# A change to a kernel

A Trainium2 kernel in Tile for eight cores. Each change is traced through the code before it is run; then its result is given, and at the end why.

## The inputs

From the reference program:

~~~python
kernel_name = 'mk_seq_preln_d1_jaxref_r8_f2696e'
_drawn_inputs = setup_float32
def setup_float32(seed: int=0):
    np.random.seed(seed)
    _w = jnp.asarray
    def _L0_attn_setup():
        import jax, jax.numpy as jnp
        import numpy as np
        NUM_HEADS = 16
        HIDDEN = 128
        HEAD = HIDDEN // NUM_HEADS
        key = jax.random.key(0)
        k1, k2 = jax.random.split(key)
        embeddings = jax.random.normal(k1, (4, 256, HIDDEN), dtype=jnp.float32)
        w_qkv = jax.random.normal(k2, (HIDDEN, 3 * HIDDEN), dtype=jnp.float32) * (1.0 / np.sqrt(HIDDEN))
        return {'embeddings': embeddings, 'w_qkv': w_qkv}
    _L0_attn_in = _L0_attn_setup()
    def _L0_ffn_setup():
        import jax, jax.numpy as jnp
        import numpy as np
        EPS = 1e-09
        key = jax.random.key(0)
        k1, k2, k3, k4 = jax.random.split(key, 4)
        B, T, H, D, E = (2, 256, 128, 128, 8)
        x = jax.random.normal(k1, (B, T, H), dtype=jnp.float32)
        gate_w = jax.random.normal(k2, (E, H), dtype=jnp.float32) * 0.02
        gate_up_proj = jax.random.normal(k3, (E, H, 2 * D), dtype=jnp.float32) * 0.02
        down_proj = jax.random.normal(k4, (E, D, H), dtype=jnp.float32) * 0.02
        return {'x': x, 'gate_w': gate_w, 'gate_up_proj': gate_up_proj, 'down_proj': down_proj}
    _L0_ffn_in = _L0_ffn_setup()
    _d = {'L0_attn_embeddings': _L0_attn_in['embeddings'], 'L0_attn_w_qkv': _L0_attn_in['w_qkv'], 'L0_ffn_gate_w': _L0_ffn_in['gate_w'], 'L0_ffn_gate_up_proj': _L0_ffn_in['gate_up_proj'], 'L0_ffn_down_proj': _L0_ffn_in['down_proj']}
    _x0 = _d['L0_attn_embeddings']
    _d['L0_attn_embeddings'] = jax.random.normal(jax.random.fold_in(jax.random.key(0), 1), (16, 512, 128), dtype=_x0.dtype)
    del _x0
    return _d
def setup_float32(seed=0):
    import zlib
    import numpy as np
    out = dict(_drawn_inputs(seed))
    spreads = {}
    factors = {'L0_ffn_gate_w': 8.0, 'L0_ffn_gate_up_proj': 8.0, 'L0_ffn_down_proj': 8.0}
    for name, (base, spread) in spreads.items():
        noise = np.random.default_rng([zlib.crc32(name.encode()), seed]).standard_normal(out[name].shape)
        drawn = base * np.exp(spread * noise) if base else spread * noise
        out[name] = jnp.asarray(drawn.astype(out[name].dtype))
    for name, factor in factors.items():
        out[name] = (out[name] * factor).astype(out[name].dtype)
    return out
def setup_inputs():
    return {k: jnp.asarray(v).astype(jnp.bfloat16) for k, v in setup_float32(0).items()}
~~~

## The kernel

This version passes the check below.

~~~python
import math
import concourse.bass as bass
from concourse import mybir
from concourse.masks import make_identity
F32 = mybir.dt.float32
BF16 = mybir.dt.bfloat16
ACT = mybir.ActivationFunctionType
ALU = mybir.AluOpType
AX = mybir.AxisListType
ENG = mybir.EngineType
NCORE = 8
H = 16
D = 8
HID = 128
NE = 8
SCALE = 1.0 / math.sqrt(128.0)
GROUPS = [list(range(8))]
F2MAX = 40.0
EPS = 1e-9
BLOCKS = [(0, 0, 2), (0, 2, 2), (1, 0, 2), (1, 2, 2)]
def input_shard_spec():
    return {"L0_attn_embeddings": (("core_a", "core_b", "hbm"), None, None)}
def kernel(tc, ins, outs):
    nc = tc.nc
    x_d = ins["L0_attn_embeddings"]
    w_d = ins["L0_attn_w_qkv"]
    gw_d = ins["L0_ffn_gate_w"]
    gu_d = ins["L0_ffn_gate_up_proj"]
    dp_d = ins["L0_ffn_down_proj"]
    out_d = outs[0]
    PSUM = bass.MemoryType.PSUM
    DRAM = bass.MemoryType.DRAM
    with (
        tc.tile_pool(name="const", bufs=1) as cp,
        tc.tile_pool(name="work", bufs=2) as wp,
        tc.tile_pool(name="pt", bufs=5) as pp,
        tc.tile_pool(name="dr", bufs=2, space=DRAM) as drp,
        tc.tile_pool(name="ps_s", bufs=2, space=PSUM) as ps_s,
        tc.tile_pool(name="ps_f", bufs=2, space=PSUM) as ps_f,
        tc.tile_pool(name="ps_o", bufs=1, space=PSUM) as ps_o,
        tc.tile_pool(name="ps_m", bufs=1, space=PSUM) as ps_m,
    ):
        x_sb = cp.tile([128, 2, 4, HID], BF16, name="x_sb")
        xr = x_d.rearrange("b (p t) h -> p b t h", t=4)
        nc.sync.dma_start(out=x_sb[:, 0], in_=xr[:, 0])
        w_sb = cp.tile([128, 384], BF16, name="w_sb")
        nc.scalar.dma_start(out=w_sb[:], in_=w_d[:, :])
        nc.sync.dma_start(out=x_sb[:, 1], in_=xr[:, 1])
        gw_sb = cp.tile([NE, HID], BF16, name="gw_sb")
        nc.sync.dma_start(out=gw_sb[:], in_=gw_d[:, :])
        gu_sb = cp.tile([128, NE, 256], BF16, name="gu_sb")
        nc.sync.dma_start(out=gu_sb[:], in_=gu_d.rearrange("e h q -> h e q"))
        dp_sb = cp.tile([128, NE, HID], BF16, name="dp_sb")
        nc.sync.dma_start(out=dp_sb[:], in_=dp_d.rearrange("e q h -> q e h"))
        warm = cp.tile([128, 512], BF16, name="warm")
        epsb = cp.tile([128, 1], F32, name="epsb")
        epsq = cp.tile([128, 1], F32, name="epsq")
        thr = cp.tile([1, 1], F32, name="thr")
        nhalf = cp.tile([128, 8], F32, name="nhalf")
        vaug = cp.tile([128, 2, 4, H, 9], BF16, name="vaug")
        vsafe = cp.tile([128, 2, 4, H, 9], BF16, name="vsafe")
        idb = cp.tile([128, 128], BF16, name="idb")
        idf = cp.tile([128, 128], F32, name="idf")
        mask = cp.tile([128, H], F32, name="mask")
        bd = cp.tile([128, H, D], F32, name="bd")
        xres = cp.tile([128, 2, 4, HID], F32, name="xres")
        nc.vector.memset(warm[:], 0.0)
        nc.vector.memset(epsb[:], 1e-5)
        nc.vector.memset(thr[:], -F2MAX)
        nc.vector.memset(nhalf[:], -0.5)
        nc.vector.memset(vaug[:, :, :, :, 8:9], 1.0)
        def head_select(t, pat):
            nc.gpsimd.memset(t, 1.0)
            nc.gpsimd.affine_select(
                out=t, in_=t, compare_op=ALU.is_ge, fill=0.0, base=0,
                pattern=[[-8, H]] + pat, channel_multiplier=1,
            )
            nc.gpsimd.affine_select(
                out=t, in_=t, compare_op=ALU.is_ge, fill=0.0, base=7,
                pattern=[[8, H]] + pat, channel_multiplier=-1,
            )
        head_select(mask[:], [])
        head_select(bd[:], [[0, D]])
        make_identity(nc, idb[:])
        nc.gpsimd.tensor_copy(xres[:, 0], x_sb[:, 0])
        nc.gpsimd.tensor_copy(xres[:, 1], x_sb[:, 1])
        kT = [cp.tile([128, 512], BF16, name=f"kT{b}") for b in range(2)]
        qT = [cp.tile([128, 512], BF16, name=f"qT{b}") for b in range(2)]
        qm = [[cp.tile([128, 512], BF16, name=f"qm{b}_{h}") for h in range(H)] for b in range(2)]
        xnT = [cp.tile([128, 512], BF16, name=f"xnT{b}") for b in range(2)]
        gwT = cp.tile([128, NE], F32, name="gwT")
        def warm_pe(n):
            for _ in range(n):
                wps = ps_s.tile([128, 512], F32, name="wps", tag="s")
                nc.tensor.matmul(wps[:], warm[:, 0:128], warm[:], start=True, stop=True)
        def guard_gram():
            gp = ps_f.tile([128, 2, 128], F32, name="gp", tag="f")
            for i in range(2):
                wi = w_sb[:, i * 128 : (i + 1) * 128]
                nc.tensor.matmul(gp[:, i], wi, wi, start=True, stop=True)
            g0 = wp.tile([128, 128], F32, name="g0")
            nc.scalar.copy(g0[:], gp[:, 0])
            return gp, g0
        def guard_norms(gp, g0):
            g1 = wp.tile([128, 128], F32, name="g1")
            nc.vector.tensor_tensor(out=g1[:], in0=g0[:], in1=gp[:, 1], op=ALU.mult)
            g2 = wp.tile([128, 128], F32, name="g2")
            gr = wp.tile([128, 1], F32, name="gr")
            nc.vector.scalar_tensor_tensor(
                out=g2[:], in0=g1[:], scalar=1.0, in1=bd[:].rearrange("p h d -> p (h d)"),
                op0=ALU.mult, op1=ALU.mult, accum_out=gr[:],
            )
            fp = ps_f.tile([1, H], F32, name="fp", tag="f")
            nc.tensor.matmul(fp[:], gr[:], mask[:], start=True, stop=True)
            return fp
        def guard_flag(fp):
            scr = wp.tile([1, H], F32, name="scr")
            flag = wp.tile([1, 1], F32, name="flag")
            nc.scalar.activation(scr[:], fp[:], ACT.Relu, bias=thr[:], accum_out=flag[:])
            return flag
        def safe_attention():
            sp = wp
            xnTs = cp.tile([128, 2, 512], BF16, name="xnTs")
            kTs = cp.tile([128, 2, 512], BF16, name="kTs")
            qTs = cp.tile([128, 2, 512], BF16, name="qTs")
            att = cp.tile([128, 2, 4, HID], F32, name="att")
            nc.gpsimd.memset(vsafe[:], 1.0)
            for b in range(2):
                for t in range(4):
                    xt = x_sb[:, b, t, :]
                    junk = sp.tile([128, HID], F32, name="junk")
                    xc = sp.tile([128, HID], F32, name="xc")
                    nm = sp.tile([128, 1], F32, name="nm")
                    var = sp.tile([128, 1], F32, name="var")
                    xn = sp.tile([128, HID], BF16, name="xns")
                    nc.scalar.activation(junk[:], xt, ACT.Copy, scale=-1.0 / HID, accum_out=nm[:])
                    nc.scalar.activation(xc[:], xt, ACT.Identity, bias=nm[:])
                    nc.scalar.activation(
                        junk[:], xc[:], ACT.Square, scale=1.0 / math.sqrt(HID), accum_out=var[:]
                    )
                    nc.gpsimd.tensor_scalar(var[:], var[:], 1e-5, None, op0=ALU.add)
                    nc.gpsimd.tensor_tensor(out=var[:], in0=var[:], in1=nhalf[:, 0:1], op=ALU.pow)
                    nc.gpsimd.tensor_scalar(xn[:], xc[:], var[:, 0:1], None, op0=ALU.mult)
                    tp = ps_m.tile([128, 128], BF16, name="tps", tag="m")
                    nc.tensor.transpose(tp[:], xn[:], idb[:])
                    nc.scalar.copy(xnTs[:, b, t * 128 : (t + 1) * 128], tp[:])
                for dst, c0 in ((qTs, 0), (kTs, 128)):
                    pr = ps_f.tile([128, 512], F32, name="prs", tag="f")
                    nc.tensor.matmul(
                        pr[:], w_sb[:, c0 : c0 + 128], xnTs[:, b, :], start=True, stop=True
                    )
                    nc.scalar.copy(dst[:, b, :], pr[:])
                vp = ps_f.tile([128, 4, H, D], F32, name="vps", tag="f")
                for t in range(4):
                    nc.tensor.matmul(
                        vp[:, t], xnTs[:, b, t * 128 : (t + 1) * 128], w_sb[:, 256:384],
                        start=True, stop=True,
                    )
                nc.scalar.copy(vsafe[:, b, :, :, 0:8], vp[:])
            with tc.For_i(0, H, 1) as h:
                for b in range(2):
                    qh = sp.tile([128, 512], BF16, name="qhs")
                    mh = sp.tile([128, 1], F32, name="mhs")
                    vh = sp.tile([128, 4, 9], BF16, name="vhs")
                    oh = sp.tile([128, 4, D], F32, name="ohs")
                    nc.gpsimd.tensor_copy(mh[:], mask[:, bass.ds(h, 1)])
                    nc.gpsimd.tensor_copy(vh[:], vsafe[:, b, :, bass.ds(h, 1), :])
                    nc.gpsimd.tensor_scalar(qh[:], qTs[:, b, :], mh[:, 0:1], None, op0=ALU.mult)
                    for t in range(4):
                        s_ps = ps_f.tile([128, 512], F32, name="sps", tag="f")
                        nc.tensor.matmul(
                            s_ps[:], qh[:, t * 128 : (t + 1) * 128], kTs[:, b, :],
                            start=True, stop=True,
                        )
                        sc = sp.tile([128, 512], F32, name="scs")
                        nc.scalar.mul(sc[:], s_ps[:], SCALE)
                        ng = sp.tile([128, 1], F32, name="ngs")
                        nc.vector.tensor_reduce(out=ng[:], in_=sc[:], op=ALU.max, axis=AX.X)
                        nc.vector.tensor_scalar(ng[:], ng[:], -1.0, None, op0=ALU.mult)
                        p = sp.tile([128, 512], BF16, name="pss")
                        nc.scalar.activation(p[:], sc[:], ACT.Exp, bias=ng[:])
                        tp = ps_m.tile([128, 512], BF16, name="tps", tag="m")
                        for kc in range(4):
                            ks = slice(kc * 128, (kc + 1) * 128)
                            nc.tensor.transpose(tp[:, ks], p[:, ks], idb[:])
                        pT = sp.tile([128, 512], BF16, name="pTs")
                        nc.scalar.copy(pT[:], tp[:])
                        op = ps_o.tile([128, 9], F32, name="ops", tag="o")
                        for kc in range(4):
                            nc.tensor.matmul(
                                op[:], pT[:, kc * 128 : (kc + 1) * 128], vh[:, kc, :],
                                start=(kc == 0), stop=(kc == 3),
                            )
                        dr = sp.tile([128, 1], F32, name="drs")
                        nc.vector.reciprocal(dr[:], op[:, 8:9])
                        nc.vector.tensor_scalar(
                            oh[:, t, :], op[:, 0:8], dr[:, 0:1], None, op0=ALU.mult
                        )
                    nc.gpsimd.tensor_copy(
                        att[:, b].rearrange("p t (h d) -> p t h d", d=D)[:, :, bass.ds(h, 1), :],
                        oh[:].unsqueeze(2),
                    )
            nc.gpsimd.tensor_tensor(out=xres[:], in0=xres[:], in1=att[:], op=ALU.add)
            nc.gpsimd.memset(w_sb[:], 0.0)
        def ln_stats(src, nt):
            st = wp.tile([128, nt, 6], F32, name=f"st{nt}")
            mv = wp.tile([128, nt, 2], F32, name=f"mv{nt}")
            for t in range(nt):
                nc.vector.bn_stats(st[:, t, :], src[:, t, :])
            for t in range(nt):
                nc.vector.bn_aggr(mv[:, t, :], st[:, t, :])
            return mv
        def ln_rstd_pool(mv, nt):
            rs = wp.tile([128, nt], F32, name=f"rs{nt}")
            nc.gpsimd.tensor_scalar(rs[:], mv[:, :, 1], 1e-5, None, op0=ALU.add)
            nc.gpsimd.tensor_tensor(out=rs[:], in0=rs[:], in1=nhalf[:, :nt], op=ALU.pow)
            return rs
        def ln_rstd_act(mv, nt):
            rs = wp.tile([128, nt], F32, name=f"rs{nt}")
            nc.scalar.activation(rs[:], mv[:, :, 1], ACT.Sqrt, bias=epsb[:])
            nc.vector.reciprocal(rs[:], rs[:])
            return rs
        def ln_apply(xn, src, mv, rs, t, eng):
            eng.tensor_scalar(
                xn, src, mv[:, t, 0:1], rs[:, t : t + 1], op0=ALU.subtract, op1=ALU.mult
            )
        class StageA:
            def __init__(self, b):
                self.b = b
            def stats(self):
                self.mv = ln_stats(x_sb[:, self.b], 4)
            def rstd(self):
                self.rs = (ln_rstd_act if self.b == 0 else ln_rstd_pool)(self.mv, 4)
            def apply(self):
                self.xn = wp.tile([128, 4, HID], BF16, name="xn")
                for t in (0, 2, 1, 3) if self.b == 0 else range(4):
                    ln_apply(
                        self.xn[:, t, :], x_sb[:, self.b, t, :], self.mv, self.rs, t,
                        nc.gpsimd if self.b == 0 and t >= 2 else nc.vector,
                    )
            def trans(self):
                tp = ps_m.tile([128, 512], BF16, name="tp", tag="m")
                for t in range(4):
                    nc.tensor.transpose(tp[:, t * 128 : (t + 1) * 128], self.xn[:, t, :], idb[:])
                self.tp = tp
            def trans_copy(self):
                nc.vector.tensor_copy(xnT[self.b][:], self.tp[:])
            def qk(self):
                b = self.b
                self.qp = ps_m.tile([128, 512], F32, name="qp", tag="m")
                nc.tensor.matmul(self.qp[:], w_sb[:, 0:128], xnT[b][:], start=True, stop=True)
                self.kp = ps_f.tile([128, 512], F32, name="kp", tag="f")
                nc.tensor.matmul(self.kp[:], w_sb[:, 128:256], xnT[b][:], start=True, stop=True)
            def q_copy(self, sl):
                nc.vector.tensor_copy(qT[self.b][:, sl], self.qp[:, sl])
            def k_copy(self, copy, sl):
                copy(kT[self.b][:, sl], self.kp[:, sl])
            def v(self):
                self.vp = ps_f.tile([128, 4, H, D], F32, name="vp", tag="f")
                for t in range(4):
                    nc.tensor.matmul(
                        self.vp[:, t], xnT[self.b][:, t * 128 : (t + 1) * 128], w_sb[:, 256:384],
                        start=True, stop=True,
                    )
            def v_copy(self):
                nc.vector.tensor_copy(vaug[:, self.b, :, :, 0:8], self.vp[:])
        LO, HI, ALL = slice(0, 256), slice(256, 512), slice(0, 512)
        def make_mask(b, h, eng, sl):
            eng.tensor_scalar(
                qm[b][h][:, sl], qT[b][:, sl], mask[:, h : h + 1], 1.0, op0=ALU.mult, op1=ALU.mult
            )
        def attn_slot(blk, i, o_ps):
            b, t0, nt = BLOCKS[blk]
            q0, nq = t0 * 128, nt * 128
            nh = 2 // nt
            heads = [i * nh + j for j in range(nh)]
            s_ps = ps_s.tile([128, nh, 4, nq], F32, name=f"s_ps{nt}", tag="s")
            for j, h in enumerate(heads):
                for kc in range(4):
                    nc.tensor.matmul(
                        s_ps[:, j, kc], kT[b][:, kc * 128 : (kc + 1) * 128],
                        qm[b][h][:, q0 : q0 + nq], start=True, stop=True,
                    )
            p = pp.tile([128, nh, 4, nq], BF16, name=f"p{nt}", tag="p")
            nc.scalar.activation(p[:], s_ps[:], ACT.Exp, scale=SCALE)
            def pv():
                for j, h in enumerate(heads):
                    for qt in range(nt):
                        for kc in range(4):
                            nc.tensor.matmul(
                                o_ps[:, qt, h, :], p[:, j, kc, qt * 128 : (qt + 1) * 128],
                                vaug[:, b, kc, h, :],
                                start=(h == 0 and qt == 0 and kc == 0), stop=(kc == 3),
                                skip_group_check=True,
                            )
            return pv
        class Post:
            def __init__(self, blk, o_ps, last):
                self.b, self.t0, self.nt = BLOCKS[blk]
                self.o_ps, self.last = o_ps, last
                self.tok = self.nt * 128
                self.ne = 2 // self.nt
                self.gu, self.gs, self.gm, self.tbs = {}, {}, {}, {}
            def norm(self):
                nt, o_ps = self.nt, self.o_ps
                rec = wp.tile([128, nt, H], F32, name=f"rec{nt}")
                nc.vector.reciprocal(rec[:], o_ps[:, :, :, 8])
                ctx = wp.tile([128, nt, H, D], F32, name=f"ctx{nt}")
                nc.vector.tensor_tensor(
                    out=ctx[:], in0=o_ps[:, :, :, 0:8],
                    in1=rec[:].unsqueeze(3).to_broadcast([128, nt, H, D]), op=ALU.mult,
                )
                self.x1 = wp.tile([128, nt, HID], F32, name=f"x1{nt}", bufs=3)
                nc.vector.tensor_tensor(
                    out=self.x1[:], in0=ctx[:].rearrange("p t h d -> p t (h d)"),
                    in1=xres[:, self.b, self.t0 : self.t0 + nt, :], op=ALU.add,
                )
                self.mv = ln_stats(self.x1, nt)
                self.rs = ln_rstd_pool(self.mv, nt)
            def ln2(self):
                nt = self.nt
                self.h2 = h2 = wp.tile([128, nt, HID], F32, name=f"h2{nt}")
                for t in range(nt):
                    ln_apply(h2[:, t, :], self.x1[:, t, :], self.mv, self.rs, t, nc.vector)
            def ln2_t(self, ts):
                nt, h2 = self.nt, self.h2
                if 0 in ts:
                    self.hp = ps_m.tile([128, nt * 128], F32, name=f"hp{nt}", tag="m")
                hp = self.hp
                for t in ts:
                    nc.tensor.transpose(hp[:, t * 128 : (t + 1) * 128], h2[:, t, :], idf[:])
                if nt - 1 in ts:
                    self.h2T32 = wp.tile([128, nt * 128], F32, name=f"h2T32{nt}")
                    nc.vector.tensor_copy(self.h2T32[:], hp[:])
                    self.h2T = wp.tile([128, nt * 128], BF16, name=f"h2T{nt}")
                    nc.vector.tensor_copy(self.h2T[:], self.h2T32[:])
            def logits(self, ts):
                nt = self.nt
                bc = [128, nt, NE]
                if 0 in ts:
                    self.lg = ps_m.tile([128, nt, NE], F32, name=f"lg{nt}", tag="m")
                lg = self.lg
                for t in ts:
                    nc.tensor.matmul(
                        lg[:, t, :], self.h2T32[:, t * 128 : (t + 1) * 128], gwT[:],
                        start=True, stop=True,
                    )
                if nt - 1 not in ts:
                    return
                mx = wp.tile([128, nt], F32, name=f"mx{nt}")
                nc.vector.tensor_reduce(out=mx[:], in_=lg[:], op=ALU.max, axis=AX.X)
                self.sh = wp.tile(bc, F32, name=f"sh{nt}")
                nc.vector.tensor_tensor(
                    out=self.sh[:], in0=lg[:], in1=mx[:].unsqueeze(2).to_broadcast(bc),
                    op=ALU.subtract,
                )
            def rexp(self):
                self.pe = wp.tile([128, self.nt, NE], F32, name=f"pe{self.nt}")
                nc.scalar.activation(self.pe[:], self.sh[:], ACT.Exp)
            def route(self):
                nt, pe = self.nt, self.pe
                bc = [128, nt, NE]
                top = wp.tile([128, nt, 8], F32, name=f"top{nt}")
                for t in range(nt):
                    nc.vector.max(out=top[:, t, :], in_=pe[:, t, :])
                sm = wp.tile([128, nt], F32, name=f"sm{nt}")
                nc.vector.tensor_reduce(out=sm[:], in_=pe[:], op=ALU.add, axis=AX.X)
                e2 = wp.tile([128, nt], F32, name=f"e2{nt}")
                nc.vector.tensor_tensor(
                    out=e2[:], in0=top[:, :, 0], in1=top[:, :, 1], op=ALU.add
                )
                nc.vector.memset(top[:, :, 2:8], -1.0)
                nc.vector.scalar_tensor_tensor(
                    out=sm[:], in0=sm[:], scalar=EPS, in1=e2[:], op0=ALU.mult, op1=ALU.add
                )
                rem = wp.tile(bc, F32, name=f"rem{nt}")
                for t in range(nt):
                    nc.vector.match_replace(
                        out=rem[:, t, :], in_to_replace=top[:, t, :],
                        in_values=pe[:, t, :], imm_value=0.0,
                    )
                nc.vector.scalar_tensor_tensor(
                    out=sm[:], in0=sm[:], scalar=EPS, in1=e2[:], op0=ALU.mult, op1=ALU.add
                )
                sel = wp.tile(bc, F32, name=f"sel{nt}")
                nc.vector.tensor_tensor(out=sel[:], in0=pe[:], in1=rem[:], op=ALU.subtract)
                nc.vector.reciprocal(sm[:], sm[:])
                self.r = wp.tile([128, NE, nt], BF16, name=f"r{nt}")
                nc.vector.scalar_tensor_tensor(
                    out=self.r[:].rearrange("p e t -> p t e"), in0=sel[:], scalar=0.5,
                    in1=sm[:].unsqueeze(2).to_broadcast(bc),
                    op0=ALU.mult, op1=ALU.mult,
                )
                self.c = wp.tile([128, NE, self.tok], BF16, name=f"c{nt}")
            def rbc_dma(self):
                nt = self.nt
                rt = ps_f.tile([NE * nt, 128], BF16, name=f"rt{nt}", tag="f")
                nc.tensor.transpose(rt[:], self.r[:].rearrange("p e t -> p (e t)"), idb[:])
                rts = wp.tile([NE * nt, 128], BF16, name=f"rts{nt}")
                nc.vector.tensor_copy(rts[:], rt[:])
                rd = drp.tile([NE * nt, 128], BF16, name=f"rd{nt}")
                nc.sync.dma_start(out=rd[:], in_=rts[:])
                self.rb = wp.tile([128, NE, self.tok], BF16, name=f"rb{nt}")
                nc.sync.dma_start(
                    out=self.rb[:].rearrange("p e q -> p (e q)"),
                    in_=rd[:].rearrange("a q -> (a q)").unsqueeze(0).to_broadcast([128, NE * self.tok]),
                )
            def rbc_pe(self):
                nt = self.nt
                per = NE // nt
                self.rb = wp.tile([128, NE, self.tok], BF16, name=f"rb{nt}")
                for i in range(nt):
                    es = slice(i * per, (i + 1) * per)
                    rb = ps_s.tile([128, per, self.tok], F32, name=f"rbp{nt}", tag="s")
                    for e in range(per):
                        for t in range(nt):
                            nc.tensor.matmul(
                                rb[:, e, t * 128 : (t + 1) * 128],
                                self.r[:, i * per + e, t : t + 1].to_broadcast([128, 128]), idb[:],
                                start=True, stop=True,
                            )
                    nc.scalar.copy(self.rb[:, es, :], rb[:])
            def gu_mm(self, i, w, gu=None):
                ne, tok = self.ne, self.tok
                if w == 0:
                    if gu is None:
                        gu = ps_f.tile([128, 2, ne, tok], F32, name=f"gu{self.nt}", tag="f")[:]
                    self.gu[i] = gu
                for j in range(ne):
                    nc.tensor.matmul(
                        self.gu[i][:, w, j], gu_sb[:, i * ne + j, w * 128 : (w + 1) * 128],
                        self.h2T[:], start=True, stop=True,
                    )
            def glu_mul(self, i):
                ne, tok, gu = self.ne, self.tok, self.gu[i]
                if i % 2 == 0:
                    self.gs[i // 2] = wp.tile([128, 2, ne, tok], BF16, name="gs", tag="gs", bufs=4)
                    self.gm[i // 2] = wp.tile([128, 2, ne, tok], BF16, name="gm", tag="gm", bufs=4)
                gs, gm = self.gs[i // 2][:, i % 2], self.gm[i // 2][:, i % 2]
                nc.vector.tensor_copy(gs, gu[:, 0])
                nc.vector.tensor_tensor(out=gm, in0=gs, in1=gu[:, 1], op=ALU.mult)
            def glu(self, j):
                ne, tok = self.ne, self.tok
                th = wp.tile([128, 2, ne, tok], BF16, name="th", tag="th", bufs=3)
                nc.scalar.activation(th[:], self.gs[j][:], ACT.Tanh, scale=0.5)
                self.tbs[j] = wp.tile([128, 2, ne, tok], BF16, name="tb", tag="tb", bufs=6)
                nc.vector.scalar_tensor_tensor(
                    out=self.tbs[j][:], in0=th[:], scalar=1.0, in1=self.gm[j][:],
                    op0=ALU.add, op1=ALU.mult,
                )
            def group(self, i, gu=None):
                self.gu_mm(i, 0, gu)
                self.gu_mm(i, 1, gu)
                self.glu_mul(i)
                if i % 2:
                    self.glu(i // 2)
            def scale(self, i, eng):
                n = 2 * self.ne
                sl = slice(i * n, (i + 1) * n)
                eng.tensor_tensor(
                    out=self.c[:, sl, :], in0=self.tbs[i][:].rearrange("p a e q -> p (a e) q"),
                    in1=self.rb[:, sl, :], op=ALU.mult,
                )
            def down(self):
                for t in range(self.nt):
                    self.down_mm(t, 0, NE)
                self.emit()
            def down_part(self, i0, i1):
                for i in range(i0, min(i1, self.nt * NE)):
                    self.down_mm(i // NE, i % NE, i % NE + 1)
            def down_mm(self, t, e0, e1):
                nt = self.nt
                if t == 0 and e0 == 0:
                    pool, tag = (ps_s, "s") if self.last else (ps_m, "m")
                    self.dn = pool.tile([128, nt, HID], F32, name=f"dn{nt}", tag=tag)
                for e in range(e0, e1):
                    nc.tensor.matmul(
                        self.dn[:, t, :], self.c[:, e, t * 128 : (t + 1) * 128], dp_sb[:, e, :],
                        start=(e == 0), stop=(e == NE - 1),
                    )
            def emit(self):
                nt, dn = self.nt, self.dn
                ob = wp.tile([128, nt * HID], BF16, name=f"ob{nt}")
                nc.vector.tensor_tensor(
                    out=ob[:], in0=self.x1[:].rearrange("p t h -> p (t h)"),
                    in1=dn[:].rearrange("p t h -> p (t h)"), op=ALU.add,
                )
                every = wp.tile([128, NCORE, nt * HID], BF16, name=f"every{nt}")
                with tc.collective(replica_groups=GROUPS, shared_outs=[every[:]], sems=1) as cc:
                    (recv,) = cc.sems
                    inc = cc.remote_dma_broadcast_einops(
                        every[:], ob[:], remote_sem=recv, repeat="R p f -> S p R f"
                    )
                    cc.wait_inc(recv, inc, acquire=[every[:]])
                ov = out_d.rearrange("(r b) (p t) h -> b p r t h", b=2, t=4)
                nc.sync.dma_start(
                    out=ov[self.b, :, :, self.t0 : self.t0 + nt, :],
                    in_=every[:].rearrange("p r (t h) -> p r t h", h=HID),
                )
        a0, a1 = StageA(0), StageA(1)
        with tc.manual_schedule():
            nc.scalar.activation(epsq[:], epsb[:], ACT.Sqrt)
            warm_pe(5)
            gp, g0 = guard_gram()
            warm_pe(3)
            a0.stats()
            fp = guard_norms(gp, g0)
            a0.rstd()
            flag = guard_flag(fp)
            warm_pe(1)
            a0.apply()
            a0.trans()
        unsafe = nc.values_load(
            flag[:].bitcast(mybir.dt.int32), engines=(ENG.PE, ENG.Activation, ENG.DVE, ENG.Pool, ENG.SP)
        )
        with tc.If(unsafe > 0):
            safe_attention()
        slots = [(blk, i) for blk in range(len(BLOCKS)) for i in range(8 * BLOCKS[blk][2])]
        pending = []
        sched = {}
        hold = set()
        def at(s, f, pri=1):
            sched.setdefault(s, []).append((pri, f))
        def run_at(s):
            for _, f in sorted(sched.pop(s, []), key=lambda e: e[0]):
                f()
        def gw():
            gwp = ps_m.tile([128, NE], BF16, name="gwp", tag="m")
            nc.tensor.transpose(gwp[:], gw_sb[:], idb[0:NE, 0:NE])
            nc.vector.tensor_copy(gwT[:], gwp[:])
        with tc.manual_schedule():
            warm_pe(2)
            a0.trans_copy()
            a0.qk()
            warm_pe(2)
            a0.k_copy(nc.scalar.copy, LO)
            a0.k_copy(nc.scalar.copy, HI)
            a0.q_copy(LO)
            make_mask(0, 0, nc.vector, LO)
            make_mask(0, 1, nc.vector, LO)
            make_identity(nc, idf[:])
            at(0, lambda: (a0.v(), a0.q_copy(HI), make_mask(0, 2, nc.vector, LO), make_mask(0, 3, nc.vector, LO), a0.v_copy()))
            for h in range(4, H):
                at(h - 3, lambda h=h: make_mask(0, h, nc.vector, LO))
            at(1, a1.stats)
            at(2, a1.rstd)
            at(4, a1.apply)
            at(5, a1.trans)
            at(6, a1.trans_copy)
            at(7, a1.qk)
            at(8, lambda: a1.q_copy(ALL))
            at(9, lambda: a1.k_copy(nc.vector.tensor_copy, ALL))
            at(10, a1.v)
            at(11, a1.v_copy)
            at(12, gw)
            for h in range(H):
                at(3 + h // 2, lambda h=h: make_mask(0, h, nc.gpsimd, HI))
                at(11 + h, lambda h=h: make_mask(1, h, nc.gpsimd, ALL))
            for s, (blk, i) in enumerate(slots):
                nt = BLOCKS[blk][2]
                if i == 0:
                    o_ps = ps_o.tile([128, nt, H, 9], F32, name=f"o_ps{nt}", tag="o")
                pv = attn_slot(blk, i, o_ps)
                pending.append(pv)
                n = 0 if s in hold else 1 if len(pending) < 4 else 2
                while n and len(pending) > 2:
                    pending.pop(0)()
                    n -= 1
                run_at(s)
                if i == 8 * nt - 1 and blk < len(BLOCKS) - 1:
                    P = Post(blk, o_ps, nt == 1)
                    hold.update({s + 3, s + 4})
                    at(s + 2, P.norm, 0)
                    at(s + 5, P.ln2, 0)
                    at(s + 7, lambda P=P: P.ln2_t(list(range(P.nt))), 0)
                    for t in range(nt):
                        at(s + 9 + t, lambda P=P, t=t: P.logits([t]), 0)
                    at(s + 10, P.rexp)
                    at(s + 13, P.route, 2)
                    nu = 4 * nt
                    for g in range(nu):
                        k = s + 9 + (5 * g) // 4
                        at(k, lambda P=P, g=g: (P.gu_mm(g, 0), P.gu_mm(g, 1), P.glu_mul(g)))
                        if g % 2:
                            at(k + 2, lambda P=P, g=g: P.glu(g // 2))
                    if blk == len(BLOCKS) - 2 and nt == 2:
                        P.last = True
                        at(s + 15, P.rbc_dma)
                        for g in range(nu // 2):
                            at(s + 20, lambda P=P, g=g: P.scale(g, nc.vector), 3)
                        at(s + 21, P.down, 3)
                    elif nt == 2:
                        at(s + 16, P.rbc_dma)
                        for g in range(nu // 2):
                            at(s + 22 + g, lambda P=P, g=g: P.scale(g, nc.gpsimd))
                        for j in range(4):
                            at(s + 28 + j, lambda P=P, j=j: P.down_part(4 * j, 4 * j + 4))
                        at(s + 32, P.emit)
                    else:
                        at(s + 11, P.rbc_pe)
                        for g in range(nu // 2):
                            at(s + 12 + g, lambda P=P, g=g: P.scale(g, nc.vector))
                        at(s + 12 + nu // 2, P.down)
            s += 1
            P = Post(len(BLOCKS) - 1, o_ps, True)
            nu = 4 * P.nt
            at(s, lambda: [pv() for pv in pending], 0)
            at(s, P.norm, 0)
            at(s + 1, P.ln2, 0)
            at(s + 1, lambda: P.ln2_t(list(range(P.nt))), 0)
            at(s + 2, lambda: P.logits(list(range(P.nt))))
            at(s + 3, P.rexp)
            for g in range(nu):
                at(s + 2 + g, lambda g=g: P.group(g), 0)
            at(s + 4, P.route)
            at(s + 5, P.rbc_pe)
            for g in range(nu // 2):
                at(s + 2 + nu + g, lambda g=g: P.scale(g, nc.vector))
            at(s + 2 + nu + nu // 2, P.down)
            for s in sorted(sched):
                run_at(s)
~~~

## The check

Each version is built for the chip and then run in the instruction-level simulator with its race detector on. The run must end, and the outputs must be finite and agree with the reference within bounds. A version can fail by a data race, a semaphore race, a deadlock, NaN or inf, wrong values, a read of memory that it has not written, or a refusal by the build. The simulator fills memory that was never written with NaN and refuses most reads of bytes that still belong to an earlier tile. Tile gives a tile its slot at its first write; tiles of one tag take their slots in the order in which the code first writes them, while other ready work may be reordered; a deadlock over slots is found when the kernel is built.

## Change 1, to the kernel above

~~~diff
--- before.py
+++ after.py
@@ -17,7 +17,7 @@
 GROUPS = [list(range(8))]
 F2MAX = 40.0
 EPS = 1e-9
-BLOCKS = [(0, 0, 2), (0, 2, 2), (1, 0, 2), (1, 2, 2)]
+BLOCKS = [(0, 0, 2), (0, 2, 2), (1, 0, 2), (1, 2, 1), (1, 3, 1)]
 def input_shard_spec():
     return {"L0_attn_embeddings": (("core_a", "core_b", "hbm"), None, None)}
 def kernel(tc, ins, outs):
@@ -394,7 +394,7 @@
                 self.c = wp.tile([128, NE, self.tok], BF16, name=f"c{nt}")
             def rbc_dma(self):
                 nt = self.nt
-                rt = ps_f.tile([NE * nt, 128], BF16, name=f"rt{nt}", tag="f")
+                rt = ps_m.tile([NE * nt, 128], BF16, name=f"rt{nt}", tag="m")
                 nc.tensor.transpose(rt[:], self.r[:].rearrange("p e t -> p (e t)"), idb[:])
                 rts = wp.tile([NE * nt, 128], BF16, name=f"rts{nt}")
                 nc.vector.tensor_copy(rts[:], rt[:])
@@ -407,11 +407,11 @@
                 )
             def rbc_pe(self):
                 nt = self.nt
-                per = NE // nt
+                per = 4 // nt
                 self.rb = wp.tile([128, NE, self.tok], BF16, name=f"rb{nt}")
-                for i in range(nt):
+                for i in range(NE // per):
                     es = slice(i * per, (i + 1) * per)
-                    rb = ps_s.tile([128, per, self.tok], F32, name=f"rbp{nt}", tag="s")
+                    rb = ps_f.tile([128, per, self.tok], F32, name=f"rbp{nt}", tag="f")
                     for e in range(per):
                         for t in range(nt):
                             nc.tensor.matmul(
@@ -448,12 +448,28 @@
                     out=self.tbs[j][:], in0=th[:], scalar=1.0, in1=self.gm[j][:],
                     op0=ALU.add, op1=ALU.mult,
                 )
-            def group(self, i, gu=None):
-                self.gu_mm(i, 0, gu)
-                self.gu_mm(i, 1, gu)
-                self.glu_mul(i)
-                if i % 2:
-                    self.glu(i // 2)
+            def wide(self, j):
+                ne, tok = 2 * self.ne, self.tok
+                gu = ps_s.tile([128, 2, ne, tok], F32, name=f"guw{self.nt}", tag="s")
+                for w in range(2):
+                    for e in range(ne):
+                        nc.tensor.matmul(
+                            gu[:, w, e], gu_sb[:, j * ne + e, w * 128 : (w + 1) * 128],
+                            self.h2T[:], start=True, stop=True,
+                        )
+                th = wp.tile([128, ne, tok], BF16, name="thw", tag="thw", bufs=2)
+                nc.scalar.activation(th[:], gu[:, 0], ACT.Tanh, scale=0.5)
+                ub = wp.tile([128, ne, tok], BF16, name="ubw", tag="ubw", bufs=2)
+                nc.scalar.copy(ub[:], gu[:, 1])
+                ta = wp.tile([128, ne, tok], BF16, name="taw", tag="taw", bufs=2)
+                nc.vector.scalar_tensor_tensor(
+                    out=ta[:], in0=th[:], scalar=1.0, in1=gu[:, 0], op0=ALU.add, op1=ALU.mult
+                )
+                tb = wp.tile([128, 2, self.ne, tok], BF16, name="tb", tag="tb", bufs=6)
+                self.tbs[j] = tb
+                nc.vector.tensor_tensor(
+                    out=tb[:].rearrange("p a e q -> p (a e) q"), in0=ta[:], in1=ub[:], op=ALU.mult
+                )
             def scale(self, i, eng):
                 n = 2 * self.ne
                 sl = slice(i * n, (i + 1) * n)
@@ -471,7 +487,7 @@
             def down_mm(self, t, e0, e1):
                 nt = self.nt
                 if t == 0 and e0 == 0:
-                    pool, tag = (ps_s, "s") if self.last else (ps_m, "m")
+                    pool, tag = (ps_o, "o") if self.last else (ps_m, "m")
                     self.dn = pool.tile([128, nt, HID], F32, name=f"dn{nt}", tag=tag)
                 for e in range(e0, e1):
                     nc.tensor.matmul(
@@ -519,6 +535,8 @@
         pending = []
         sched = {}
         hold = set()
+        late = []
+        LATE = max(i for i, blk in enumerate(BLOCKS[:-1]) if blk[2] == 2)
         def at(s, f, pri=1):
             sched.setdefault(s, []).append((pri, f))
         def run_at(s):
@@ -568,9 +586,15 @@
                     n -= 1
                 run_at(s)
                 if i == 8 * nt - 1 and blk < len(BLOCKS) - 1:
-                    P = Post(blk, o_ps, nt == 1)
+                    P = Post(blk, o_ps, blk >= LATE)
                     hold.update({s + 3, s + 4})
                     at(s + 2, P.norm, 0)
+                    if nt == 1:
+                        at(s + 5, P.ln2, 0)
+                        at(s + 7, lambda P=P: P.ln2_t([0]), 0)
+                        at(s + 8, lambda P=P: P.logits([0]), 0)
+                        late.append(P)
+                        continue
                     at(s + 5, P.ln2, 0)
                     at(s + 7, lambda P=P: P.ln2_t(list(range(P.nt))), 0)
                     for t in range(nt):
@@ -579,43 +603,44 @@
                     at(s + 13, P.route, 2)
                     nu = 4 * nt
                     for g in range(nu):
-                        k = s + 9 + (5 * g) // 4
+                        k = s + 9 + ((7 * g) // 4 if blk < LATE else g)
                         at(k, lambda P=P, g=g: (P.gu_mm(g, 0), P.gu_mm(g, 1), P.glu_mul(g)))
                         if g % 2:
                             at(k + 2, lambda P=P, g=g: P.glu(g // 2))
-                    if blk == len(BLOCKS) - 2 and nt == 2:
-                        P.last = True
+                    if blk >= LATE:
                         at(s + 15, P.rbc_dma)
-                        for g in range(nu // 2):
-                            at(s + 20, lambda P=P, g=g: P.scale(g, nc.vector), 3)
-                        at(s + 21, P.down, 3)
-                    elif nt == 2:
+                        late.append(P)
+                    else:
                         at(s + 16, P.rbc_dma)
                         for g in range(nu // 2):
                             at(s + 22 + g, lambda P=P, g=g: P.scale(g, nc.gpsimd))
                         for j in range(4):
                             at(s + 28 + j, lambda P=P, j=j: P.down_part(4 * j, 4 * j + 4))
                         at(s + 32, P.emit)
-                    else:
-                        at(s + 11, P.rbc_pe)
-                        for g in range(nu // 2):
-                            at(s + 12 + g, lambda P=P, g=g: P.scale(g, nc.vector))
-                        at(s + 12 + nu // 2, P.down)
-            s += 1
-            P = Post(len(BLOCKS) - 1, o_ps, True)
-            nu = 4 * P.nt
-            at(s, lambda: [pv() for pv in pending], 0)
-            at(s, P.norm, 0)
-            at(s + 1, P.ln2, 0)
-            at(s + 1, lambda: P.ln2_t(list(range(P.nt))), 0)
-            at(s + 2, lambda: P.logits(list(range(P.nt))))
-            at(s + 3, P.rexp)
-            for g in range(nu):
-                at(s + 2 + g, lambda g=g: P.group(g), 0)
-            at(s + 4, P.route)
-            at(s + 5, P.rbc_pe)
-            for g in range(nu // 2):
-                at(s + 2 + nu + g, lambda g=g: P.scale(g, nc.vector))
-            at(s + 2 + nu + nu // 2, P.down)
-            for s in sorted(sched):
-                run_at(s)
+            for k in sorted(sched):
+                run_at(k)
+            for pv in pending:
+                pv()
+        P = Post(len(BLOCKS) - 1, o_ps, True)
+        P.norm()
+        P.ln2()
+        P.ln2_t(list(range(P.nt)))
+        P.logits(list(range(P.nt)))
+        P.rexp()
+        for j in range(2 * P.nt):
+            P.wide(j)
+        P.route()
+        P.rbc_pe()
+        for Q in late[::-1]:
+            if Q.nt == 1:
+                Q.rexp()
+                for j in range(2):
+                    Q.wide(j)
+                Q.route()
+                Q.rbc_pe()
+            for j in range(2 * Q.nt):
+                Q.scale(j, nc.vector)
+            Q.down()
+        for j in range(2 * P.nt):
+            P.scale(j, nc.vector)
+        P.down()
~~~

### Trace

1. Hunks in order.
   - `BLOCKS`: the last two-tile block splits into `(1, 2, 1), (1, 3, 1)`. There are now five blocks, and tiles named with `nt` = 1 come into use.
   - `rbc_dma`: `rt` moves from `ps_f`/"f" to `ps_m`/"m".
   - `rbc_pe`: `per = 4 // nt`, and the tile moves from `ps_s` to `ps_f`.
   - `group` is replaced by `wide`: `guw` in `ps_s`, new tags thw, ubw and taw, and the existing tag tb.
   - `down_mm`: a last block's `dn` moves from `ps_s` to `ps_o`/"o".
   - `late` and `LATE` are added.
   - Loop: `last` becomes `blk >= LATE`, an `nt == 1` branch with `continue` is added, and the gate spacing changes to 7g/4 or g.
   - Tail: straight code, dedented out of `with tc.manual_schedule()`.

2. Constants. `BLOCKS[:-1]` has `nt` 2, 2, 2, 1, so `LATE` = 2. Slots are 0-15, 16-31, 32-47, 48-55 and 56-63. A Post is therefore made at s = 15, 31, 47 and 55, with `last` False, False, True, True.

3. PSUM space. "s" stays at 1024 fp32, two banks, times 2. "f" is one bank times 2, "o" one bank and "m" one bank, for a total of 8. `guw` is [128, 2, 4, 128] fp32, which is 4096 bytes; w = 0 and w = 1 each fill a bank, and each matmul writes 512 bytes inside one bank. `rbp1` is [128, 4, 128] fp32, one bank. `rt2` is [16, 128] BF16 and fits. `dn2` takes 1024 bytes of "o", below the 1152 of `o_ps2`. Space closes.

4. Operands of `wide`. The `scalar_tensor_tensor` takes `th` from SBUF and `gu[:, 0]` from PSUM. The Trainium skill's PSUM page allows a VectorE instruction one PSUM tensor input, and there is one here. The next multiply reads `ta` and `ub`, both in SBUF and both written just above. The arithmetic is (1 + tanh(g/2))·g·u, with the 0.5 still in `route`. Legal, and the same function.

5. Is `o_ps` turned over correctly with an 8-slot block? At s + 1 and s + 2 the last two `pv` calls of the block are popped, then `norm` runs at s + 2, and slots s + 3 and s + 4 hold. At s + 5 five `p` tiles are pending and `bufs=5`. For s = 55 this gives `norm` at 57, before block 4's first `pv` at 60. Closed by the two-deep `pending` and `at(s + 2, P.norm, 0)`; the hold only moves that first `pv` from 58 to 60.

6. `ps_m` has `bufs=1`, so each "m" tile must be read for the last time before the next is written. Block 0 (s = 15): `hp` at 22, `lg` at 24-25, `rt` at 31, `dn` from 43 (`down_part`) until `emit` at 47. Block 1 (s = 31): `hp` at 38, `lg` at 40-41, `rt` at 47. At 47 both `emit` of block 0 and `rbc_dma` of block 1 have priority 1. The sort is stable and `emit` was inserted at slot 15, so it comes first. That trip closes.

7. Block 1 continues: `at(s + 28 + j, ...down_part...)` puts `dn` at 59, 60, 61 and 62, and `at(s + 32, P.emit)` reads it at 63. Its `last` is False, so `dn` is in `ps_m`, tag "m". The slot is occupied from 59 until `emit` at 63.
   Does any "m" tile fall between? Block 2 (s = 47): `hp` at 54, `lg` at 56-57, then `at(s + 15, P.rbc_dma)` at 62, whose `rt` is now an "m" tile. Block 3 (s = 55): `at(s + 7, lambda P=P: P.ln2_t([0]), 0)` at 62 writes `hp1`, tag "m", and `logits([0])` at 63 with priority 0 writes `lg1`, tag "m".

8. Order at slot 62. Priority 0 comes first: `hp1`'s transpose on TensorE, then the DVE copies `h2T32` and `h2T`. Then priority 1: block 1's `down_part(12, 16)` on TensorE, block 2's gate work, and `rbc_dma`. At slot 63, `logits` of block 3 (priority 0) precedes `emit` of block 1 (priority 1).
   The `hp1` transpose needs the "m" slot, which is freed only after `emit`'s `tensor_tensor` reads `dn`. That read needs `down_part(12, 16)`, which stands after the `hp1` transpose in TensorE's written order. On DVE the `h2T32` copy also stands before `emit`. With the written order kept, this is a cycle on one slot. Even without `hp1`, `rt` makes a second one: the `rts` copy stands on DVE before `emit` and needs the `rt` transpose, which needs `emit`.

9. Could the cycle be dissolved by reordering? Tag order requires only that `dn` be written before `hp1`; a scheduler free to advance ready work could run `down_part(12, 16)` and `emit` first. These lines are inside `with tc.manual_schedule()`, whose definition is not printed. The name and the slot-by-slot placement indicate that written order is kept. In the earlier version every "m" tile of the slot loop was read out before the next was written: block 2 had `rt` in "f", and no Post stood at 55. So the older text fits strict order, while the changed one does not.

10. Other tags in the loop. `tb` has six slots: block 1's four are written at 43, 47, 50 and 54 and read by `scale` at 53-56; block 2's come at 59, 61, 63 and 65. At 54 only block 1's are live. Block 2's `gu` tiles in "f" come one per slot and each is read by its own `glu_mul`. These close.

11. Tail. The final P's `wide` takes two `tb` slots, making six live with block 2's four. Block 3's `wide` then needs a seventh while block 2's `scale` stands later in the code. This part is outside manual scheduling, so ready work may move ahead: block 2's `c2`, `rb2` and `tbs` depend on nothing in block 3, and its scales can free slots. `dn` tiles in "o" follow `P.norm`'s reads and each is released by its `emit`. No forced cycle here.

12. Outputs and fresh names. `emit` writes `self.t0 : self.t0 + nt` with t0 = 2, then 3, covering the old range 2-3. `x11` has three buffers for two users. `r1`, `c1` and `rb1` have two slots for blocks 3 and 4. New SBUF is around 30 KiB and well clear of the limit.

13. Weighing. Sizes, operands, arithmetic and tail slots close. What remains is the single `ps_m` slot at slots 59-63, where `hp1`, `rt` and `lg1` are written between block 1's `dn` and the `emit` that releases it. In written order it is a certain slot deadlock, found at the build. The only escape is reordering within the manual schedule. The forecast is a deadlock.

Verdict before the run: it deadlocks (chance of passing: 20 in 100).

### Result

The version deadlocked.

~~~text
concourse.bass_interp.DeadlockException: Deadlock detected!
Tile hp1_2146 (needed by I-2147, InstMatmult from kernel.py::331) is waiting for a slot of tag 'm' of pool 'ps_m' (bufs=1); all of that tag's slots are held by dn2_2014.
If the tiles on a line above must be live at the same time, raise bufs= for their tag or give some of them another tag.
Core 0, ins I-2149, InstTensorCopy from kernel.py::334 deadlocked waiting for instruction I-2147, InstMatmult from kernel.py::331 to complete in instruction I-2149
Core 0, ins I-2151, InstTensorCopy from kernel.py::336 deadlocked waiting for instruction I-2149, InstTensorCopy from kernel.py::334 to complete in instruction I-2151
Core 0, ins I-2152, InstMatmult from kernel.py::493 deadlocked waiting for instruction I-2147, InstMatmult from kernel.py::331 to start in instruction I-2152
Core 0, ins I-2153, InstMatmult from kernel.py::493 deadlocked waiting for instruction I-2152, InstMatmult from kernel.py::493 to start in instruction I-2153
Core 0, ins I-2154, InstMatmult from kernel.py::493 deadlocked waiting for instruction I-2153, InstMatmult from kernel.py::493 to start in instruction I-2154
Core 0, ins I-2157, InstMatmult from kernel.py::430 deadlocked waiting for instruction I-2155, InstMatmult from kernel.py::493 to start in instruction I-2157
Core 0, ins I-2158, InstMatmult from kernel.py::430 deadlocked waiting for instruction I-2157, InstMatmult from kernel.py::430 to start in instruction I-2158
Core 0, ins I-2161, InstTensorCopy from kernel.py::440 deadlocked waiting for instruction I-2158, InstMatmult from kernel.py::430 to complete in instruction I-2161
Core 0, ins I-2161, InstTensorCopy from kernel.py::440 deadlocked waiting for instruction I-2157, InstMatmu
~~~

## Trying a fix

Step 8 found it: hp1_2146 waits for the one ps_m slot held by dn2_2014, behind I-2147. Block 1 must release dn2 before slot 62, which also clears rt. Moving down_part and emit two slots earlier does so without another PSUM bank.

~~~diff
--- before.py
+++ after.py
@@ -616,6 +616,6 @@
                             at(s + 22 + g, lambda P=P, g=g: P.scale(g, nc.gpsimd))
                         for j in range(4):
-                            at(s + 28 + j, lambda P=P, j=j: P.down_part(4 * j, 4 * j + 4))
-                        at(s + 32, P.emit)
+                            at(s + 26 + j, lambda P=P, j=j: P.down_part(4 * j, 4 * j + 4))
+                        at(s + 30, P.emit)
             for k in sorted(sched):
                 run_at(k)
~~~

Block 1 then writes dn2 at 57-60, after its scales at 53-56 and after block 2's lg2 is read at 57; emit at 61 precedes hp1 and rt at 62. Block 0 shifts to 41-45, after lg2 at 41. Eight banks remain. The hidden risk is the tail, where block 3's seventh tb waits for block 2's later scale; reordering outside the manual schedule should free it. Chance of passing: 80 in 100.

The patched version passed the check.

The run confirms that closing block 1's `dn2` at 61, before `hp1` and `rt` at 62, clears the build; it was not run on a chip. The patch cures the fault and keeps the change, giving up two slots of slack between `scale` and `down_part`, for block 0 too. "Block 1 must release dn2 before slot 62" is too strong: `ln2_t`, `logits` and `rbc_dma` could be placed later instead.

## Why change 1 failed

The deciding rule is from the message: one "m" slot, held until its tile's last read, and matmuls that start in written order. Where each engine's written order is kept, a tile may not be written ahead of the instructions that release its slot if one of these, or work it needs, stands behind that write on the same engine or behind a reader of the new tile. Before the change `rt` was in "f" and no Post stood at 55, so nothing claimed "m" while block 1's `dn` was open.

On a chip. The build stops while the instructions are being ordered, so no program exists and nothing reaches a chip.

The trace in hindsight. The forecast of a deadlock was right, and for the right cause: steps 7 and 8 placed `hp1` against block 1's `dn`, the pair that the message names.

Step 12 is false in "around 30 KiB": the added tiles (thw, ubw, taw, `every1`, `rb1`, `c1` and the smaller `nt` = 1 ones) come to about 24 KiB.

Step 9 rested on a guess that `tc.manual_schedule()` keeps written order; the message's start-order chain on the matmuls supports it. Step 11 assumed reordering in the tail, where a seventh `tb` is needed; the patched version keeps that tail and passed, which settles the doubt. Step 8's second cycle through `rt` was not run alone; in the patched version `rt` is written after `emit`.

To carry over. When a tile moves to a single-slot PSUM tag, or a new stage writes that tag inside a manually ordered schedule, list every tile of the tag by slot and priority, and check that each one's last read is written before the next one's first write.
